# A change to a kernel

A Trainium2 kernel in raw Bass. Each change is traced through the code before it is run; then its result is given, and at the end why.

## The inputs

The reference program's inputs, by name, type and shape:

~~~text
L0_attn_x: float32 [8, 512, 128]
L0_attn_Wq: float32 [128, 128]
L0_attn_bq: float32 [128]
L0_attn_Wdown: float32 [128, 32]
L0_attn_bdown: float32 [32]
L0_attn_Wup: float32 [32, 256]
L0_attn_bup: float32 [256]
L0_attn_Wout: float32 [128, 128]
L0_attn_bout: float32 [128]
L0_ffn_ln1_weight: float32 [128]
L0_ffn_ln1_bias: float32 [128]
L0_ffn_ln2_weight: float32 [128]
L0_ffn_ln2_bias: float32 [128]
L0_ffn_qkv_weight: float32 [192, 128]
L0_ffn_proj_weight: float32 [128, 128]
L0_ffn_router_weight: float32 [128, 8]
L0_ffn_moe_w1: float32 [8, 128, 256]
L0_ffn_moe_w2: float32 [8, 256, 128]
~~~

## The kernel

This version passes the check below. Parts that the changes do not touch are left out, as marked.

~~~python
from contextlib import ExitStack
import numpy as np
import concourse.bass as bass
from concourse import mybir
F32 = mybir.dt.float32
BF16 = mybir.dt.bfloat16
U32 = mybir.dt.uint32
ALU = mybir.AluOpType
ACT = mybir.ActivationFunctionType
AX_X = mybir.AxisListType.X
P = 128
S, T, D = 8, 512, 128
TT = T // P
NT = S * TT
H, HD = 16, 8
LAT = 32
G, QH = 4, 4
GW = (QH + 2) * HD
QKV = G * GW
E, FF, TOPK = 8, 256, 2
FH = FF // P
CAP = int(np.ceil(S * T * TOPK / E * 1.25))
CT = CAP // P
SLOTS = E * CAP
HALVES = NT * E // P
EPS = 1e-5
SCALE = float(1.0 / np.sqrt(np.float32(HD)))
NEG = -3.0e38
TURNS = [(kind, int(h), g) for kind, h in ("z0", "z1", "z2", "x0", "z3", "b0", "x1", "b1", "x2", "x3", "b2", "b3") for g in range(2)]
PIECES = [("qkv", h, j) for h in range(TT) for j in reversed(range(S // 2))]
PIECE_BANK, VALUE_BANK, SUM_BANK = 2, 3, 4
PROJ_GROUPS = [(5, 0, 3), (6, 3, 6), (7, 6, 8)]
PQ = D + E
ZQ = QKV + E
# ... lines 35 to 46 stand in the diff
OUT_AFTER = {0: 1, 2: 2, 3: 3, 6: 4}
POOL_GATES = S - 1
TAIL_BANKS, PE_ROWS = 4, 6
LAST_TURNED, LAST_OUT = (6, 0), (2, 3)
# ... lines 51 to 57 stand in the diff
        def ps(name, shape, dt=F32):
            return ctx.enter_context(nc.psum_tensor(name, shape, dt))
        def sem(name):
            return ctx.enter_context(nc.semaphore(name))
        def room(of, at, *shape):
            n = int(np.prod(shape))
            names = [f"a{k}" for k in range(len(shape))]
            return of[:, at:at + n].rearrange(f"p ({' '.join(names)}) -> p {' '.join(names)}", **dict(zip(names, shape)))
        first = dict(identf=identf, ln1w=ln1w, wqkv=wqkv, ln1b=ln1b, wrouter=wrouter, ln2w=ln2w)
        later = dict(wdown=wdown, bdown=bdown, wq=wq, bq=bq, wupk=wupk, wupv=wupv, wproj=wproj, ln2b=ln2b,
                     wout=wout, bout=bout.rearrange("(o d) -> o d", o=1), ones1=ones1, rev8=rev8, ebase=ebase, dump=dump, tri=tri, allones=allones, earlier=earlier)
        sizes = dict(identf=[P, P], ln1w=[P, 1], ln1b=[P, 1], wqkv=[P, QKV], wdown=[P, LAT], bdown=[LAT, 1], wq=[P, D], bq=[1, D],
                     wupk=[LAT + 1, D], wupv=[LAT + 1, D], wproj=[P, D],
                     ln2w=[P, 1], ln2b=[P, 1], wrouter=[P, E], wout=[P, D], bout=[1, D], ones1=[1, P], rev8=[P, E], ebase=[P, E],
                     dump=[P, TOPK * NT], tri=[P, P], allones=[P, P], earlier=[P, HALVES * NT * E])
        wx = sb("wx", [P, 4, D])
        parts = dict(wq=wx[:, 0, :], wupk=wx[0:LAT + 1, 1, :], wupv=wx[0:LAT + 1, 2, :], bq=wx[0:1, 3, :])
        C = {n: parts[n] if n in parts else sb("c_" + n, sizes[n], BF16 if n in ("tri", "allones", "earlier") else F32) for n in [*first, *later]}
        wz = sb("wz", [P, ZQ])
        keep = sb("keep", [P, 1])
        router = sb("router", [P, 2 * E])
        m33 = sb("m33", [LAT + 1, P])
        eps = sb("eps", [P, 2])
        xn_all = sb("xn_all", [P, TT, S, D])
        rows_all = sb("rows_all", [P, TT * S * ROW])
        block_q = room(rows_all, 0, TT, G, S, QH * HD)
        block_kv = sb("block_kv", [P, TT, S, ZQ - D])
        q_copy = room(block_kv[:].rearrange("p a s c -> p (a s c)"), 0, S, 2 * D)
        z2x = room(rows_all, 0, TT, S, ROW)
        xr = room(rows_all, 0, S, TT, D)
        qkv_h = sb("qkv_h", [P, 3, S, TT * D])
        k_all, v_all = qkv_h[:, 1], qkv_h[:, 2]
# ... lines 90 to 96 stand in the diff
        stat = sb("stat", [P, NT, 6])
        rows_of = "mean spread dev dev_z inv inv_z off off_z dif sq ratio mean2 dev2 inv2 off2".split()
        mom = sb("mom", [P, len(rows_of), NT])
        flat = sb("flat", [P, 8 * CAP])
        zb = room(flat, 0, 2, S, D)
        wpx = room(flat, 10064, PQ)
        zT = room(flat, 2048, 2, S * P)
        bT = room(flat, 4096, S * P)
        block_out = room(flat, 5120, 2, S, D)
        less0, only0 = room(flat, 7168, P), room(flat, 7296, P)
        wqkv_s, router_s = room(flat, 7424, QKV), room(flat, 7616, E)
        spread2, spread2b, wprojT = room(flat, 7680, P), room(flat, 7808, P), room(flat, 7936, P)
        rlog = room(flat, 8064, NT, E)
        rtmp = room(flat, 8320, NT, E)
        xe = room(flat, 0, 2, CT, ROW)
        xeT = room(flat, 2 * CT * ROW, CAP)
        hT = room(flat, 2 * CT * ROW + CAP, FH, CAP)
        ye = room(flat, 2 * CT * ROW + 3 * CAP, 2, CT, D)
        w1_sb = room(flat, 2 * CT * ROW + 5 * CAP, 2, FF)
        w2_sb = room(flat, 2 * CT * ROW + 5 * CAP + 2 * FF, 2, FH, D)
        yg = room(flat, 0, S, TT, TOPK, D)
        aoT = sb("aoT", [P, T])
        def score_pair(s, p):
            return prodA if (s, p) <= (PE_SCORES, 0) else prodC
# ... lines 121 to 125 left out
        def from_key(kind, par, t):
            at = (t * S - t * (t - 1) // 2) * QH * HD
            return room(prod, (2 * kind + par) * 2 * UNIT, 2, UNIT)[:, :, at:at + (S - t) * QH * HD]
        grid = 2 * S * S * QH
        sc = score[:].rearrange("p l m -> p (l m)")[:, 0:grid].rearrange("p (l m t) -> p l m t", l=2, t=S)
        sc2 = [score[:].rearrange("p l m -> p (l m)")[:, (1 + i) * grid:(2 + i) * grid].rearrange("p (l m t) -> p l m t", l=2, t=S) for i in range(2)]
        ssum = [hsum[:, i, :].rearrange("p (l m) -> p l m", l=2) for i in range(2)]
        logit = sb("logit", [P, NT, E])
        best = sb("best", [P, TOPK, NT])
        onehot = room(flat, 2048, TOPK, NT, E)
        place = room(flat, 2560, NT, E)
        kept = room(flat, 2816, NT, E)
        placed = room(flat, 3072, TOPK, NT, E)
        tmp1 = sb("tmp1", [P, NT])
        slot = sb("slot", [P, TOPK, NT])
# ... lines 141 to 148 stand in the diff
        banks = ps("banks", [P, 8 * T])
        bank = [banks[:, i * T:(i + 1) * T] for i in range(8)]
        smax = bank[VALUE_BANK][:, S * G * HD:S * G * HD + 2 * S * QH].rearrange("p (l m) -> p l m", l=2)
        names = """first_in consts_in filled folds_made scaled_made wz_ready wz_kept lat_ready lat_kept wx_ready wx_kept
            router_made turned_w_kept router_ready router_kept wpx_kept
# ... lines 154 to 160 stand in the diff
        W = {n: sem(n) for n in names}
        x_in = [sem(f"x_in{i}") for i in range(TT)]
        w_in, ye_out, y_out = ([sem(f"{n}{i}") for i in range(2)] for n in ("w_in", "ye_out", "y_out"))
# ... lines 164 to 166 left out
        def wait_past(eng, name, count):
            if count > 0:
                eng.wait_ge(W[name] if isinstance(name, str) else name, count)
        n_first, n_consts = 16 * len(first), 16 * len(later)
        chunks = [(i, min(T, CAP - i)) for i in range(0, CAP, T)]
        assert len(chunks) == 3
        PARTS = 3 + 3 * FH + 3
        def mrow(name, h, end=None):
            return mom[:, rows_of.index(name), h * S:(end or h + 1) * S]
        def turn_of(kind, h, g):
            k = TURNS.index((kind, h, g))
            return k + 1, bank[k % 2]
        def piece_of(kind, i, j):
            k = PIECES.index((kind, i, j))
# ... lines 181 to 187 left out
        def block_value(h, par, t):
            return block_kv[:, h, t, 2 * par * 2 * HD:2 * (par + 1) * 2 * HD].rearrange("p (l w) -> p l w", l=2)[:, :, HD:]
        def head_outside(s):
# ... lines 191 to 197 stand in the diff
            return eng.tensor_tensor(dst.rearrange("p (h g d) -> p h g d", h=H, g=H),
                                     (bank[Q_BANK[s]][:, at] if q is None else q).rearrange("p (h d) -> p h d", d=HD).unsqueeze(2).broadcast_to([P, H, H, HD]),
                                     k_all[:, s, at].rearrange("p (g d) -> p g d", d=HD).unsqueeze(1).broadcast_to([P, H, H, HD]), ALU.mult)
        def pv_product(eng, s, a):
            p = score[:, s % 2, a * H * H:(a + 1) * H * H].rearrange("p (h g) -> p h g", g=H)
            v = bank[V_BANK[s]][:, a * D:(a + 1) * D]
            if head_outside(s):
                return eng.tensor_tensor(value_pair(s, a // 2)[:, a % 2, :].rearrange("p (h g d) -> p h g d", g=H, h=H),
                                         p.unsqueeze(3).broadcast_to([P, H, H, HD]),
                                         v.rearrange("p (g d) -> p g d", g=H).unsqueeze(1).broadcast_to([P, H, H, HD]), ALU.mult)
            return eng.tensor_tensor(value_pair(s, a // 2)[:, a % 2, :].rearrange("p (h d g) -> p h d g", g=H, h=H),
                                     p.unsqueeze(2).broadcast_to([P, H, HD, H]),
                                     v.rearrange("p (d g) -> p d g", g=H).unsqueeze(1).broadcast_to([P, H, HD, H]), ALU.mult)
        @block.sync
        def _(sp):
            def load_x(h):
                sp.dma_start(xn_all[:, h], x.rearrange("s (a p) d -> p a s d", p=P)[:, h]).then_inc(x_in[h], 16)
            load_x(0)
            for n, src in first.items():
                sp.dma_start(C[n][:], src).then_inc(W["first_in"], 16)
            for h in range(1, TT):
# ... lines 219 to 237 stand in the diff
            sp.wait_ge(W["index_done"], 1)
            sp.wait_ge(W["scattered"], 16 * NT * TOPK)
            load_rows(0)
            load_rows(1)
            sp.dma_start(xr, x.rearrange("s (a p) d -> p (s a) d", p=P).rearrange("p (s a) d -> p s a d", a=TT)).then_inc(W["tail_in"], 16)
            for e in range(E - 2):
                sp.wait_ge(W["part_kept"], PARTS * e + 3)
                sp.wait_ge(W["told"], e + 1)
                load_rows(e + 2)
                sp.wait_ge(W["part_ready"], PARTS * (e + 1))
                load_weights(e + 2)
            for par in range(2):
                sp.wait_ge(ye_out[par], 16 * CT * (E // 2))
            for s in range(S):
                sp.dma_start(yg[:, s].rearrange("p a k d -> p a (k d)"),
                             expert_d[1 + s * T * TOPK:1 + (s + 1) * T * TOPK, :].rearrange("(a p k) d -> p a (k d)", p=P, k=TOPK)).then_inc(moe_in[s], 16)
            for s in range(POOL_GATES):
                sp.wait_ge(W["pool_res"], s + 1)
                sp.dma_start(out[s].rearrange("(a p) d -> p a d", p=P), xr[:, s]).then_inc(y_out[s % 2], 16)
            for p in range(2):
                sp.wait_ge(W["res_done"], p + 1)
                sp.dma_start(out[S - 1].rearrange("(a p) d -> p a d", p=P)[:, 2 * p:2 * p + 2], xr[:, S - 1, 2 * p:2 * p + 2]).then_inc(y_out[1], 16)
            sp.wait_ge(y_out[0], 16 * (S // 2))
            sp.wait_ge(y_out[1], 16 * (S // 2 + 1))
# ... lines 262 to 268 stand in the diff
            V.memset(m33[LAT:LAT + 1], 0.0).then_inc(W["filled"], 1)
            V.memset(only0, 0.0)
            dve.wait_ge(W["filled"], 1)
            V.memset(m33[LAT:LAT + 1, 0:1], 1.0)
            V.memset(sc, NEG).then_inc(W["filled"], 1)
            count = {"moments": 0, "route": 0, "own": 0, "q_read": 0, "v_read": 0, "pool_read": 0}
# ... lines 275 to 283 left out
            def spreads(h, end, mean, dev, done):
# ... lines 285 to 292 left out
                V.scalar_tensor_tensor(dev, dif, float(D // 4), sq, ALU.mult, ALU.add).then_inc(W[done], 1)
            def scales(h, end, nth):
                dve.wait_ge(W["dev_done"], nth)
                at = rows_of.index("inv")
# ... lines 297 to 300 left out
                V.scalar_tensor_tensor(mrow("off_z", h, end), mrow("mean", h, end), -1.0, mrow("inv_z", h, end), ALU.mult, ALU.mult).then_inc(W["off_done"], 1)
# ... lines 302 to 313 left out
            def fold():
                dve.wait_ge(W["first_in"], n_first)
                V.tensor_scalar(keep[:], C["identf"][:, 0:1], -1.0, 1.0, ALU.mult, ALU.add)
                V.tensor_copy(only0[:, 0:1], C["ln1b"][:])
                V.tensor_scalar(less0, C["identf"][:], C["identf"][:, 0:1], None, ALU.subtract).then_inc(W["folds_made"], 1)
# ... lines 319 to 332 left out
            def scores_of_unit(u):
# ... lines 334 to 342 left out
                V.tensor_reduce(smax, sc, AX_X, ALU.max).then_inc(W["s_max"], 1)
                dve.wait_ge(W["s_max"], u + 1)
                V.tensor_tensor(sc2[par], sc, smax.unsqueeze(3).broadcast_to([P, 2, S * QH, S]), ALU.subtract).then_inc(W["s_diff"], 1)
            def values_of_unit(u):
# ... lines 347 to 349 left out
                V.tensor_reduce(ssum[par], sc2[par], AX_X, ALU.add).then_inc(W["s_sum"], 1)
# ... lines 351 to 360 left out
            def keep_unit(u):
# ... lines 362 to 366 left out
                for l in range(2):
                    at = (2 * par + l) * QH * HD
# ... lines 369 to 372 left out
            def step(ins):
                link("route", ins)
            by_token = lambda v, h, end: v.rearrange("p (s a) e -> p a s e", a=TT)[:, h:end]
            token_row = lambda v, h, end: v.rearrange("p (s a) -> p a s", a=TT)[:, h:end]
            def residual(h):
                dve.wait_ge(W["piece_kept"], piece_of("qkv", h, 0)[0])
                J = slice(h * S, (h + 1) * S)
                V.tensor_tensor(rlog[:, J], block_kv[:, h, :, QKV - D:], mrow("ratio", h).unsqueeze(2).broadcast_to([P, S, E]), ALU.mult).then_inc(W["row_of_logits"], 1)
# ... lines 381 to 400 left out
            def choices(h, end, nth):
# ... lines 402 to 404 left out
                V.scalar_tensor_tensor(mrow("off2", h, end), mrow("mean2", h, end), -1.0, mrow("inv2", h, end), ALU.mult, ALU.mult).then_inc(W["off2_done"], 1)
# ... lines 406 to 422 left out
                V.tensor_tensor(by_token(mask16[:], h, end), by_token(onehot[:, 0], h, end), by_token(onehot[:, 1], h, end), ALU.add).then_inc(W["mask_done"], 1)
# ... lines 424 to 432 left out
            dve.wait_ge(W["consts_in"], n_consts)
            V.tensor_scalar(ebase1[:], C["ebase"][:], 1.0, None, ALU.add)
            residual(TT - 2)
            spreads(0, TT - 1, "mean2", "dev2", "spread2_done")
# ... lines 437 to 440 left out
            dump = C["dump"][:].rearrange("p (k n) -> p k n", k=TOPK)
            residual(TT - 1)
            spreads(TT - 1, TT, "mean2", "dev2", "spread2_done")
# ... lines 444 to 454 stand in the diff
            step(V.reciprocal(gate[:, 0, :], tmp1[:]))
            V.tensor_copy(z2x[:, :, :, 0], gates[:, 0])
            V.tensor_tensor(z2x[:, :, :, ROW - 2], gates[:, 1], gates[:, 0], ALU.mult)
            dve.wait_ge(W["pos_ready"], 1)
            pos = bank[0][:, 0:NT * E].rearrange("p (n e) -> p n e", e=E)
            flat_ne = lambda v: v.rearrange("p k n e -> p k (n e)")
            step(V.tensor_tensor(place, pos, each(ebase1[:], NT), ALU.add))
# ... lines 462 to 467 stand in the diff
            V.scalar_tensor_tensor(scatter_at[:], slot[:], -1.0, behind, ALU.add, ALU.add).then_inc(W["index_done"], 1)
            def own(ins):
                link("own", ins)
            def pairs(s, p):
                dve.wait_ge(W["q_ready"], s + 1)
                dve.wait_ge(W["k_kept"], s + 1)
                if s in POOL_SCORES and p == 1:
                    n = list(POOL_SCORES).index(s)
                    dve.wait_ge(W["pool_made"], n + 1)
# ... lines 477 to 487 stand in the diff
                link("q_read", m)
                own(V.tensor_reduce(score[:, s % 2, 2 * p * H * H:2 * (p + 1) * H * H], score_pair(s, p).rearrange("p l (m d) -> p (l m) d", d=HD), AX_X, ALU.add))
# ... lines 490 to 503 stand in the diff
                own(V.tensor_reduce(hmax[:, s % 2], src, AX_X, ALU.max))
                V.tensor_tensor(src, src, hmax[:, s % 2].unsqueeze(2).broadcast_to([P, TT * H, H]), ALU.subtract).then_inc(W["row_diff"], 1)
            def totals(s):
                dve.wait_ge(W["row_exp"], s + 1)
                own(V.tensor_reduce(hsum[:, s % 2], rows(score[:, s % 2]), AX_X, ALU.add))
                own(V.reciprocal(hsum[:, s % 2], hsum[:, s % 2]))
            def values(s, p):
                dve.wait_ge(W["v_ready"], s + 1)
                if (s, p) == (0, 1):
                    dve.wait_ge(W["qk_summed"], 1)
# ... lines 514 to 524 left out
            def normalize_last(p):
                at = slice(2 * p * D, 2 * (p + 1) * D)
                V.tensor_tensor(k_all[:, S - 1, at].rearrange("p (m d) -> p m d", d=HD), k_all[:, S - 1, at].rearrange("p (m d) -> p m d", d=HD),
                                hsum[:, (S - 1) % 2, 2 * p * H:2 * (p + 1) * H].unsqueeze(2).broadcast_to([P, 2 * H, HD]), ALU.mult).then_inc(W["ao_done"], 1)
            def normalize(s):
                if s in PE_PV:
                    dve.wait_ge(W["pv_summed"], 2 * PE_PV.index(s) + 2)
                    src = head_bank(s)
                else:
                    src = k_all[:, s]
                V.tensor_tensor(k_all[:, s].rearrange("p (m d) -> p m d", d=HD), src.rearrange("p (m d) -> p m d", d=HD),
                                hsum[:, s % 2].unsqueeze(2).broadcast_to([P, TT * H, HD]), ALU.mult).then_inc(W["ao_done"], 1)
            def row_sum(s):
                dve.wait_ge(moe_in[s], 16)
                n = 2 * (s - PE_ROWS)
                V.tensor_tensor(yg[:, s, :, 0, :], yg[:, s, :, 0, :], yg[:, s, :, 1, :], ALU.add).then_inc(W["row_sum"], 1)
                dve.wait_ge(W["row_sum"], n + 1)
                V.tensor_tensor(yg[:, s, :, 0, :], yg[:, s, :, 0, :], xn_all[:, :, s, :], ALU.add).then_inc(W["row_sum"], 1)
            def gated_last(p):
                at = slice(2 * p * D, 2 * (p + 1) * D)
                dve.wait_ge(W["silu_done"], S)
                dve.wait_ge(W["attn_ready"], S + p)
                V.tensor_tensor(v_all[:, S - 1, at], v_all[:, S - 1, at], bank[LAST_OUT[p]][:, 0:2 * D], ALU.mult).then_inc(W["gate_done"], 1)
# ... lines 548 to 554 stand in the diff
            for s in range(S):
                if s < S - 1:
                    differences(s)
# ... lines 558 to 579 left out
        def _(pe):
            M = nc.tensor
# ... lines 582 to 593 left out
            M.matmul(bank[5][:, QKV:ZQ], less0, router_s, start=True, stop=True).then_inc(W["wz_ready"], 1)
# ... lines 595 to 614 left out
            pe.wait_ge(W["consts_in"], n_consts)
            M.matmul(bank[5][0:LAT, 0:D], C["wdown"][:], less0, start=True, stop=True)
            M.transpose(bank[5][:, D:2 * D], C["wproj"][:], C["identf"][:]).then_inc(W["lat_ready"], 1)
# ... lines 618 to 621 left out
            M.matmul(bank[6][:, 2 * D:3 * D], m33[:], C["wupv"][:], start=True, stop=True).then_inc(W["wx_ready"], 1)
# ... lines 623 to 626 left out
            M.matmul(bank[7][:, 2 * E:3 * E], wprojT, router_s, start=True, stop=True).then_inc(W["router_ready"], 1)
# ... lines 628 to 662 left out
            def q_read(s):
                pe.wait_ge(W["q_read"], sum(1 if i in POOL_SCORES else 2 for i in range(s + 1)))
# ... lines 665 to 678 left out
            def project_k(s):
# ... lines 680 to 682 left out
                wait_past(pe, "k_kept", s)
                project_heads(s, bank[OUT_BANK], 1).then_inc(W["k_ready"], 1)
# ... lines 685 to 689 left out
            def project_v(s):
# ... lines 691 to 698 left out
                else:
                    pe.wait_ge(W["tot_kept"], 1)
# ... lines 701 to 729 left out
            pe.wait_ge(W["mask_done"], 2)
# ... lines 731 to 734 left out
            i.then_inc(W["tot_ready"], 1)
            M.matmul(bank[0][:, 0:NT * E], C["tri"][:], mask, start=True, stop=False)
            pe.wait_ge(W["tot_kept"], 1)
# ... lines 738 to 740 left out
            i.then_inc(W["pos_ready"], 1)
            def expert(e):
                par = e % 2
                def free(k):
                    if PARTS * e + k >= BANKS:
                        pe.wait_ge(W["part_kept"], PARTS * e + k - BANKS + 1)
                    return bank[k % BANKS]
                for q in range(3):
                    dst = free(q)
                    pe.wait_ge(xe_in[3 * par + q], 16 * (e // 2 + 1))
                    for a in range(4 * q, min(4 * q + 4, CT)):
                        i = M.transpose(dst[:, (a % 4) * P:(a % 4 + 1) * P], xe[:, par, a, 2:2 + D], C["identf"][:])
                    i.then_inc(W["part_ready"], 1)
                pe.wait_ge(w_in[par], 32 * (e // 2 + 1))
                for f in range(FH):
                    for m, (at, n) in enumerate(chunks):
                        dst = free(3 + 3 * f + m)
                        pe.wait_ge(W["part_kept"], PARTS * e + m + 1)
                        M.matmul(dst[:, 0:n], w1_sb[:, par, f * P:(f + 1) * P], xeT[:, at:at + n],
                                 start=True, stop=True).then_inc(W["part_ready"], 1)
                for q in range(3):
                    dst = free(3 + 3 * FH + q)
                    pe.wait_ge(W["part_kept"], PARTS * e + 3 + 3 * (FH - 1) + q + 1)
                    for a in range(4 * q, min(4 * q + 4, CT)):
                        for f in range(FH):
# ... lines 766 to 776 stand in the diff
                pe.wait_ge(W["pv_made"], 2 * n + p + 1)
                if s < S // 2:
                    wait_past(pe, "ao_done", PE_PV[n - 1] + 1 if n else 0)
                else:
                    q_read(S - 1)
                for g in range(H):
                    i = M.matmul(head_bank(s)[:, 2 * p * D:2 * (p + 1) * D].rearrange("p (a h d) -> p a h d", a=2, h=H), C["identf"][:],
                                 value_pair(s, p).rearrange("p a (h g d) -> p g a h d", g=H, h=H)[:, g], start=(g == 0), stop=(g == H - 1))
                i.then_inc(W["pv_summed"], 1)
            def attention_out(s):
                pe.wait_ge(W["ao_done"], s + 1 if s < S - 2 else S)
                wait_past(pe, "attn_done", s)
                for a in range(TT):
                    i = M.transpose(bank[OUT_BANK][:, a * P:(a + 1) * P], k_all[:, s, a * D:(a + 1) * D], C["identf"][:])
# ... lines 791 to 804 left out
            def last_bias(p):
                M.matmul(bank[LAST_OUT[p]][:, 0:2 * D].rearrange("p (a d) -> p a d", a=2), C["ones1"][:], C["bout"][:].unsqueeze(1).broadcast_to([1, 2, D]), start=True, stop=False)
            def attention_out_last(p):
                pe.wait_ge(W["ao_done"], S + p)
                for a in range(2):
                    i = M.transpose(bank[LAST_TURNED[p]][:, a * P:(a + 1) * P], k_all[:, S - 1, (2 * p + a) * D:(2 * p + a + 1) * D], C["identf"][:])
                i.then_inc(W["ao_ready"], 1)
                pe.wait_ge(W["aoT_done"], S + p)
                for a in range(2):
                    i = M.matmul(bank[LAST_OUT[p]][:, a * D:(a + 1) * D], aoT[:, (2 * p + a) * P:(2 * p + a + 1) * P], C["wout"][:], start=False, stop=(a == 1))
                i.then_inc(W["attn_ready"], 1)
            project_v(1)
            for s in range(1, S):
                project_k(s)
            project_q(2)
# ... lines 820 to 827 stand in the diff
            project_q(4)
            pe.wait_ge(W["row_diff"], PE_SCORES + 1)
            attention_out(0)
            sum_values(1, 0)
            sum_values(1, 1)
            pe.wait_ge(W["index_done"], 1)
            q_read(2)
# ... lines 835 to 852 left out
            pe.wait_ge(W["part_kept"], PARTS * E)
# ... lines 854 to 873 left out
        def _(act):
# ... lines 875 to 888 left out
            def keep_turned(kind, h, g, dst):
                k, src = turn_of(kind, h, g)
                act.wait_ge(W["turned"], k)
                A.copy(dst[:, g * T:(g + 1) * T], src[:]).then_inc(W["turn_kept"], 1)
# ... lines 893 to 897 left out
            def keep_qkv(h, pieces):
                for j in pieces:
                    k, src = piece_of("qkv", h, j)
                    act.wait_ge(W["piece_ready"], k)
                    two = src[:, 0:2 * ZQ].rearrange("p (a c) -> p a c", a=2)
                    A.copy(block_q[:, h, :, 2 * j:2 * j + 2, :].rearrange("p g a c -> p a g c"), two[:, :, 0:D].rearrange("p a (g c) -> p a g c", g=G))
                    A.copy(block_kv[:, h, 2 * j:2 * j + 2, :], two[:, :, D:]).then_inc(W["piece_kept"], 1)
            def keep_normed(h):
                for g in range(2):
                    k, src = turn_of("x", h, g)
                    act.wait_ge(W["turned"], k)
                    A.activation(v_all[:, g * TT:(g + 1) * TT, h * D:(h + 1) * D], src[:].rearrange("p (s d) -> p s d", s=TT), ACT.Identity,
                                 bias=C["identf"][:, 0:1], scale=keep[:]).then_inc(W["turn_kept"], 1)
            def keep_block(h):
                wait_past(act, "proj_ready", 3 * h)
                for g in range(2):
# ... lines 914 to 924 stand in the diff
            def place_values(h):
                act.wait_ge(W["piece_kept"], piece_of("qkv", h, 0)[0])
                wait_past(act, "pv_prod", 2 * h)
                A.copy(bank[VALUE_BANK][:, 0:S * G * HD].rearrange("p (s g d) -> p s g d", s=S, g=G),
                       block_kv[:, h, :, 0:QKV - D].rearrange("p s (g w) -> p s g w", g=G)[:, :, :, HD:]).then_inc(W["v_placed"], 1)
            def exponentials_of_unit(u):
                act.wait_ge(W["s_diff"], u + 1)
                A.activation(sc2[u % 2], sc2[u % 2], ACT.Exp, scale=SCALE).then_inc(W["s_exp"], 1)
            def second_roots(h, end, nth):
                act.wait_ge(W["spread2_done"], nth)
                A.activation(mrow("dev2", h, end), mrow("dev2", h, end), ACT.Sqrt, bias=eps[:, 0:1], scale=1.0 / D).then_inc(W["dev2_done"], 1)
            def rows_of_slots(h):
                act.wait_ge(W["off2_done"], 1 if h < TT - 1 else 2)
                act.wait_ge(W["qk_prod"], 2 * TT * S)
                for s in range(S):
                    i = A.activation(z2x[:, h, s, 2:2 + D], xn_all[:, h, s, :], ACT.Identity, bias=mrow("off2", h)[:, s:s + 1], scale=mrow("inv2", h)[:, s:s + 1])
                i.then_inc(W["z2_done"], 1)
            def first_roots(h, end, nth):
                act.wait_ge(W["spread_done"], nth)
                A.activation(mrow("dev_z", h, end), mrow("spread", h, end), ACT.Sqrt, bias=eps[:, 1:2], scale=(1.0 + EPS) / D)
                A.activation(mrow("dev", h, end), mrow("spread", h, end), ACT.Sqrt, bias=eps[:, 0:1], scale=1.0 / D).then_inc(W["dev_done"], 1)
# ... lines 946 to 949 left out
            A.activation(router_s, C["wrouter"][:], ACT.Copy, scale=C["ln2w"][:]).then_inc(W["scaled_made"], 1)
# ... lines 951 to 954 left out
            A.copy(wz[:, QKV:], bank[5][:, QKV:ZQ]).then_inc(W["wz_kept"], 1)
# ... lines 956 to 969 left out
            act.wait_ge(W["consts_in"], n_consts)
            act.wait_ge(W["lat_ready"], 1)
            A.copy(m33[0:LAT, 1:], bank[5][0:LAT, 1:D])
            A.copy(m33[0:LAT, 0:1], C["bdown"][:]).then_inc(W["lat_kept"], 1)
            A.activation(spread2, C["identf"][:], ACT.Identity, bias=C["ln2w"][:], scale=0.0)
            A.activation(spread2b, C["identf"][:], ACT.Identity, bias=C["ln2b"][:], scale=0.0).then_inc(W["router_made"], 1)
            A.copy(wprojT, bank[5][:, D:2 * D]).then_inc(W["turned_w_kept"], 1)
# ... lines 977 to 980 left out
            A.copy(wx[:, 3, :].rearrange("p (g d) -> p g d", d=HD), three[:, 2].rearrange("p (d g) -> p g d", d=HD)).then_inc(W["wx_kept"], 1)
            act.wait_ge(W["router_ready"], 1)
            A.copy(router[:], bank[7][:, 0:2 * E]).then_inc(W["router_kept"], 1)
            A.copy(wpx[:, D:], bank[7][:, 2 * E:3 * E]).then_inc(W["wpx_kept"], 1)
# ... lines 985 to 1014 left out
            act.wait_ge(W["tot_ready"], 1)
            A.copy(tot16[:], bank[1][:, 0:NT * E]).then_inc(W["tot_kept"], 1)
            act.wait_ge(W["diff_done"], 1)
            A.activation(gate[:, 1, :], tmp1[:], ACT.Exp).then_inc(W["route_exp"], 1)
            def exponentials(s):
                act.wait_ge(W["row_diff"], s + 1)
                A.activation(score[:, s % 2, :], score[:, s % 2, :], ACT.Exp, scale=SCALE).then_inc(W["row_exp"], 1)
            def expert(e):
                par = e % 2
                wait_past(act, "part_ready", PARTS * e)
                for m, (at, n) in enumerate(chunks):
                    act.wait_ge(W["part_ready"], PARTS * e + m + 1)
                    A.activation(xeT[:, at:at + n], bank[m % BANKS][:, 0:n], ACT.Identity, bias=C["ln2b"][:], scale=C["ln2w"][:]).then_inc(W["part_kept"], 1)
                for f in range(FH):
                    for m, (at, n) in enumerate(chunks):
                        k = 3 + 3 * f + m
                        act.wait_ge(W["part_ready"], PARTS * e + k + 1)
                        A.activation(hT[:, f, at:at + n], bank[k % BANKS][:, 0:n], ACT.Gelu_apprx_tanh).then_inc(W["part_kept"], 1)
                if e in EXPONENTIAL_WITHIN:
                    exponentials(EXPONENTIAL_WITHIN[e])
                act.wait_ge(W["gate_known"], e + 1)
                wait_past(act, ye_out[par], 16 * CT * (e // 2))
                for q in range(3):
# ... lines 1038 to 1044 stand in the diff
                wait_past(act, "attn_ready", s)
                A.copy(aoT[:], bank[OUT_BANK]).then_inc(W["aoT_done"], 1)
                act.wait_ge(W["attn_ready"], s + 1)
                A.copy(k_all[:, s, :], bank[OUT_BANK]).then_inc(W["attn_done"], 1)
            def keep_attention_last(p):
                act.wait_ge(W["ao_ready"], S + p)
                act.wait_ge(W["attn_ready"], S - 1)
                A.copy(aoT[:, 2 * p * P:2 * (p + 1) * P], bank[LAST_TURNED[p]][:, 0:2 * P]).then_inc(W["aoT_done"], 1)
# ... lines 1053 to 1086 left out
            keep_attention_last(0)
            gates(S - 1)
            keep_attention_last(1)
# ... lines 1090 to 1095 stand in the diff
                q = block_q[:, h, 2 * par:2 * par + 2].rearrange("p l s (q d) -> p l (s q) d", d=HD)
                for t in reversed(range(S)):
                    pool.wait_ge(W["piece_kept"], piece_of("qkv", h, t // 2)[0])
                    Q.tensor_tensor(from_key(0, par, t).rearrange("p l (m d) -> p l m d", d=HD), q[:, :, t * QH:],
                                    block_key(h, par, t).unsqueeze(2).broadcast_to([P, 2, (S - t) * QH, HD]), ALU.mult).then_inc(W["qk_prod"], 1)
            for u in range(2 * TT):
                key_products(u)
            def score_products(s):
                n = list(POOL_SCORES).index(s)
                pool.wait_ge(W["k_kept"], s + 1)
                pool.wait_ge(W["q_copied"], n + 1)
                wait_past(pool, "pool_read", n)
# ... lines 1108 to 1114 stand in the diff
                    for s in [i for i, after in POOL_SCORES.items() if after < 0]:
                        score_products(s)
                pool.wait_ge(W["z2_done"], h + 1)
                for s in range(S):
                    n = s * TT + h
                    for k, part in enumerate((FIRST, SECOND)):
# ... lines 1121 to 1142 stand in the diff
                if e + 1 < E:
# ... lines 1144 to 1153 stand in the diff
                pool.wait_ge(W["silu_done"], s + 1)
                pool.wait_ge(W["attn_done"], s + 1)
                Q.tensor_tensor(v_all[:, s, :], v_all[:, s, :], k_all[:, s, :], ALU.mult).then_inc(W["pool_gate"], 1)
                pool.wait_ge(W["pool_gate"], s + 1)
                Q.tensor_tensor(xr[:, s], xr[:, s], v_all[:, s, :].rearrange("p (a d) -> p a d", a=TT), ALU.add).then_inc(W["pool_res"], 1)
def kernel(L0_attn_x, L0_attn_Wq, L0_attn_bq, L0_attn_Wdown, L0_attn_bdown, L0_attn_Wup, L0_attn_bup, L0_attn_Wout,
# ... lines 1160 to 1164 left out
    wup = np.concatenate([np.asarray(L0_attn_Wup), np.asarray(L0_attn_bup)[None]]).reshape(LAT + 1, H, 2, HD)
    col = lambda v: np.asarray(v).reshape(-1, 1)
    own = np.ascontiguousarray
# ... lines 1168 to 1172 left out
    arrays = dict(
# ... lines 1174 to 1180 left out
        identf=np.eye(P, dtype=np.float32), ones1=np.ones((1, P), np.float32),
        earlier=own(np.kron(np.triu(np.ones((NT, NT), np.float32), 1), np.eye(E, dtype=np.float32))
                    .reshape(HALVES, P, NT * E).transpose(1, 0, 2)).reshape(P, -1).astype(bf16),
# ... lines 1184 to 1186 left out
        dump=(SLOTS + TOPK * token + np.arange(TOPK)[None, :, None]).reshape(P, -1).astype(np.float32),
# ... lines 1188 to 1194 left out
~~~

## The check

Each version is built for the chip and then run in the instruction-level simulator with its race detector on. The run must end, and the outputs must be finite and agree with the reference within bounds. A version can fail by a data race, a semaphore race, a deadlock, NaN or inf, wrong values, a read of memory that it has not written, or a refusal by the build. The simulator fills memory that was never written with NaN and refuses most reads of bytes that still belong to an earlier tile.

## Change 1, to the kernel above

~~~diff
--- before.py
+++ after.py
@@ -35,12 +35,14 @@
 PE_PV = [0, 1, 2, 6]
 Q_BANK = (2, 3, 2, 5, 3, 5, 3, 5)
 V_BANK = (4, 1, 4, 4, 6, 4, 6, 4)
-PE_SCORES, SCORE_BANK = 1, (0, 7)
+PE_SCORES, SCORE_BANK = 1, 0
 POOL_SCORES = {3: -1, 4: 0, 5: 1, 6: 3}
 BANKS = 3
 HEAD_BANK, LATE_HEAD_BANK, OUT_BANK = 6, 5, 7
+ORDER = [i // 2 + i % 2 * (E // 2) for i in range(E)]
 ROW = D + 4
 FIRST, SECOND = slice(0, D + 2), slice(2, ROW)
+FIRST_EMPTY = 3
 EXPONENTIAL_AFTER = {0: 3, 2: 4}
 EXPONENTIAL_WITHIN = {5: 5}
 COPY_AFTER = {0: 5, 2: 6}
@@ -51,7 +53,7 @@
 def build(nc, x, wq, bq, wdown, bdown, wupk, wupv, wout, bout, ln1w, ln1b, ln2w, ln2b,
           wqkv, wproj, wrouter, w1, w2, cos, sin, identf, ones1, tri, allones, rev8, ebase, dump, earlier, out):
     slots_d = nc.dram_tensor("slot_rows", (SLOTS + S * T * TOPK, ROW), F32, kind="Internal").ap()
-    expert_d = nc.dram_tensor("expert_rows", (SLOTS + TOPK * CAP, D), F32, kind="Internal").ap()
+    expert_d = nc.dram_tensor("expert_rows", (SLOTS + TOPK * CAP + FIRST_EMPTY, D), F32, kind="Internal").ap()
     with ExitStack() as ctx:
         def sb(name, shape, dt=F32):
             return ctx.enter_context(nc.sbuf_tensor(name, shape, dt))
@@ -90,7 +92,7 @@
         pool_prod = room(qkv_h[:, 0].rearrange("p s c -> p (s c)"), 0, 2, H * H * HD)
         prod = sb("prod", [P, 6 * H * H * HD])
         prodA, prodB, prodC = (room(prod, i * 2 * H * H * HD, 2, H * H * HD) for i in range(3))
-        zeros = room(prodC[:, 1, :], 0, 1, ROW)
+        empty = room(prod, 12288 - 2 * CT * ROW, 2, CT, ROW)
         score = sb("score", [P, 2, TT * H * H])
         hmax = sb("hmax", [P, 2, TT * H])
         hsum = sb("hsum", [P, 2, TT * H])
@@ -141,8 +143,7 @@
         other = sb("other", [P, TOPK, NT])
         gate = sb("gate", [P, TOPK, NT])
         ebase1 = sb("ebase1", [P, E])
-        gate_e, to_e, none_e = sb("gate_e", [P, 2, CT]), sb("to_e", [P, 2, CT]), sb("none_e", [P, 2, CT])
-        to_at = sb("to_at", [P, 2, CT], U32)
+        gate_e, to_e, to_at = sb("gate_e", [P, 3, CT]), sb("to_e", [P, 3, CT]), sb("to_at", [P, 3, CT], U32)
         tot16 = sb("tot16", [P, NT * E], BF16)
         mask16 = sb("mask16", [P, NT, E], BF16)
         scatter_at = sb("scatter_at", [P, TOPK, NT], U32)
@@ -154,7 +155,7 @@
             moments spread_done dev_done off_done zb_done zb_part xn_done turned turn_kept piece_ready piece_kept ratio_done
             qk_prod qk_score s_max s_diff s_exp s_sum s_rsum v_placed pv_prod pv_ready unit_kept
             proj_ready h1_done proj_read spread2_done dev2_done off2_done z2_done row_of_logits
-            route diff_done route_exp mask_done tot_ready tot_kept pos_ready index_done zero_done zero_out zero_rows scattered
+            route diff_done route_exp mask_done tot_ready tot_kept pos_ready index_done empty_clear empty_made zero_out zero_rows scattered
             q_ready q_read k_ready k_kept v_ready v_read q_copied pool_made pool_read qk_summed own row_diff row_exp pv_made pv_summed ao_done ao_ready aoT_done attn_ready attn_done
             part_ready part_kept told gate_known to_known
             tail_in tail_sum row_sum silu_done gate_done res_done pool_gate pool_res""".split()
@@ -191,7 +192,7 @@
             return s in PE_PV
         def qk_product(eng, dst, s, a, q=None):
             at = slice(a * D, (a + 1) * D)
-            if s == PE_SCORES:
+            if s == PE_SCORES and a < 2:
                 return eng.tensor_tensor(dst.rearrange("p (d h g) -> p d h g", h=H, g=H),
                                          bank[Q_BANK[s]][:, at].rearrange("p (h d) -> p d h", d=HD).unsqueeze(3).broadcast_to([P, HD, H, H]),
                                          k_all[:, s, at].rearrange("p (d g) -> p d g", d=HD).unsqueeze(2).broadcast_to([P, HD, H, H]), ALU.mult)
@@ -219,19 +220,20 @@
                 load_x(h)
             for n, src in later.items():
                 sp.dma_start(C[n][:], src).then_inc(W["consts_in"], 16)
-            sp.wait_ge(W["zero_done"], 1)
-            for k in range(CT):
-                sp.dma_start(slots_d[k * E * P:(k + 1) * E * P, :].rearrange("(p a) d -> p a d", p=P),
-                             zeros.broadcast_to([P, E, ROW])).then_inc(W["zero_out"], 16)
+            sp.wait_ge(W["empty_made"], 1)
+            for par in range(2):
+                for a in range(CT):
+                    sp.dma_start(slots_d[0:SLOTS, :].rearrange("(r e a p) d -> p r a e d", r=2, a=CT, p=P)[:, par, a],
+                                 empty[:, par, a:a + 1, :].broadcast_to([P, E // 2, ROW])).then_inc(W["zero_out"], 16)
             for s in range(S):
                 sp.dma_start(expert_d[1 + s * E * P:1 + (s + 1) * E * P, :].rearrange("(p a) d -> p a d", p=P),
-                             zeros[:, :, 0:D].broadcast_to([P, E, D])).then_inc(W["zero_rows"], 16)
+                             empty[:, 0, 0:1, 2:2 + D].broadcast_to([P, E, D])).then_inc(W["zero_rows"], 16)
             def load_weights(e):
-                sp.dma_start(w1_sb[:, e % 2], w1[e]).then_inc(w_in[e % 2], 16)
-                sp.dma_start(w2_sb[:, e % 2], w2[e].rearrange("(f p) d -> p f d", p=P)).then_inc(w_in[e % 2], 16)
+                sp.dma_start(w1_sb[:, e % 2], w1[ORDER[e]]).then_inc(w_in[e % 2], 16)
+                sp.dma_start(w2_sb[:, e % 2], w2[ORDER[e]].rearrange("(f p) d -> p f d", p=P)).then_inc(w_in[e % 2], 16)
             def load_rows(e):
                 for q, (at, n) in enumerate(chunks):
-                    sp.dma_start(xe[:, e % 2, at // P:(at + n) // P], slots_d[e * CAP + at:e * CAP + at + n, :]
+                    sp.dma_start(xe[:, e % 2, at // P:(at + n) // P], slots_d[ORDER[e] * CAP + at:ORDER[e] * CAP + at + n, :]
                                  .rearrange("(a p) d -> p a d", p=P)).then_inc(xe_in[3 * (e % 2) + q], 16)
             load_weights(0)
             load_weights(1)
@@ -262,7 +264,6 @@
         @block.vector
         def _(dve):
             V = nc.vector
-            V.memset(zeros, 0.0).then_inc(W["zero_done"], 1)
             V.memset(eps[:, 0:1], EPS)
             V.memset(eps[:, 1:2], EPS * EPS)
             V.memset(zb[:, :, :, 0:1], 1.0)
@@ -444,11 +445,14 @@
             dve.wait_ge(W["spread2_done"], 2)
             centred(TT - 1, TT)
             choices(TT - 1, TT, 2)
+            less = mrow("dev2", 0, TT).rearrange("p (a s) -> p a s", s=S)
+            of_end = tmp1[:].rearrange("p (a s) -> p a s", s=S)
+            step(V.scalar_tensor_tensor(less, of_end, 2.0 * CAP, token_row(dump[:, 1], 0, TT), ALU.mult, ALU.subtract))
+            step(V.scalar_tensor_tensor(less, of_end, float(E // 2), less, ALU.is_le, ALU.add))
             V.tensor_tensor(tmp1[:], mrow("sq", 0, TT), mrow("dif", 0, TT), ALU.subtract).then_inc(W["diff_done"], 1)
             dve.wait_ge(W["z2_done"], 1)
             told = [z2x[:, :, :, c].rearrange("p a s -> p a s") for c in (1, ROW - 1)]
-            for k in range(TOPK):
-                i = V.tensor_scalar(told[k], token_row(dump[:, k], 0, TT), float(1 - SLOTS), None, ALU.add)
+            V.tensor_scalar(told[0], token_row(dump[:, 0], 0, TT), float(1 - SLOTS), None, ALU.add)
             dve.wait_ge(W["route_exp"], 1)
             gates = gate[:].rearrange("p k (a s) -> p k a s", s=S)
             step(V.tensor_scalar(tmp1[:], gate[:, 1, :], 1.0, None, ALU.add))
@@ -462,6 +466,7 @@
             step(V.scalar_tensor_tensor(kept, pos, float(CAP), place, ALU.is_lt, ALU.mult))
             step(V.tensor_tensor(flat_ne(placed), flat_ne(onehot), kept.rearrange("p n e -> p (n e)").unsqueeze(1).broadcast_to([P, TOPK, NT * E]), ALU.mult))
             step(V.tensor_reduce(slot[:], placed, AX_X, ALU.add))
+            V.scalar_tensor_tensor(told[1], token_row(slot[:, 1], 0, TT), -2.0, less, ALU.mult, ALU.subtract)
             step(V.tensor_scalar(other[:], slot[:], 0.0, None, ALU.is_equal))
             step(V.scalar_tensor_tensor(placed[:, 0, 0:TOPK * NT // E].rearrange("p n e -> p (n e)").rearrange("p (k n) -> p k n", k=TOPK), dump, 1.0, other[:], ALU.add, ALU.mult))
             behind = placed[:, 0, 0:TOPK * NT // E].rearrange("p n e -> p (n e)").rearrange("p (k n) -> p k n", k=TOPK)
@@ -477,11 +482,9 @@
                     link("pool_read", V.tensor_reduce(score[:, s % 2, 2 * p * H * H:], pool_prod.rearrange("p l (m d) -> p (l m) d", d=HD), AX_X, ALU.add))
                     return
                 wait_past(dve, "own", count["own"])
-                if s > PE_SCORES:
-                    dve.wait_ge(W["qk_summed"], 2)
                 for i in range(2):
                     m = qk_product(V, score_pair(s, p)[:, i, :], s, 2 * p + i)
-                if s == PE_SCORES:
+                if (s, p) == (PE_SCORES, 0):
                     m.then_inc(W["q_read"], 1)
                     count["q_read"] += 1
                     return
@@ -490,14 +493,14 @@
             rows = lambda v: v.rearrange("p (m g) -> p m g", g=H)
             def differences(s):
                 if s == PE_SCORES:
-                    dve.wait_ge(W["qk_summed"], 2)
                     half = TT * H // 2
-                    for p in range(2):
-                        i = V.tensor_reduce(hmax[:, s % 2, p * half:(p + 1) * half], rows(bank[SCORE_BANK[p]]), AX_X, ALU.max)
+                    parts = [(rows(bank[SCORE_BANK]), slice(0, half)), (rows(score[:, s % 2, half * H:]), slice(half, 2 * half))]
+                    dve.wait_ge(W["qk_summed"], 1)
+                    for src, at in parts:
+                        i = V.tensor_reduce(hmax[:, s % 2, at], src, AX_X, ALU.max)
                     own(i)
-                    for p in range(2):
-                        i = V.tensor_tensor(rows(score[:, s % 2, p * half * H:(p + 1) * half * H]), rows(bank[SCORE_BANK[p]]),
-                                            hmax[:, s % 2, p * half:(p + 1) * half].unsqueeze(2).broadcast_to([P, half, H]), ALU.subtract)
+                    for src, at in parts:
+                        i = V.tensor_tensor(rows(score[:, s % 2, at.start * H:at.stop * H]), src, hmax[:, s % 2, at].unsqueeze(2).broadcast_to([P, half, H]), ALU.subtract)
                     i.then_inc(W["row_diff"], 1)
                     return
                 src = rows(score[:, s % 2])
@@ -548,7 +551,7 @@
                 dve.wait_ge(W["gate_done"], p + 1)
                 dve.wait_ge(W["tail_in"], 16)
                 V.tensor_tensor(xr[:, S - 1, 2 * p:2 * p + 2], xr[:, S - 1, 2 * p:2 * p + 2], v_all[:, S - 1, at].rearrange("p (a d) -> p a d", a=2), ALU.add).then_inc(W["res_done"], 1)
-            dve.wait_ge(W["zero_out"], 16 * CT)
+            dve.wait_ge(W["zero_out"], 16 * 2 * CT)
             dve.wait_ge(W["zero_rows"], 16 * S)
             pairs(0, 0)
             pairs(0, 1)
@@ -766,11 +769,11 @@
                             i = M.matmul(dst[:, (a % 4) * P:(a % 4 + 1) * P], hT[:, f, a * P:(a + 1) * P],
                                          w2_sb[:, par, f, :], start=(f == 0), stop=(f == FH - 1))
                     i.then_inc(W["part_ready"], 1)
-            def sum_scores(p):
-                pe.wait_ge(W["q_read"], 2 * PE_SCORES + p + 1)
+            def sum_scores():
+                pe.wait_ge(W["q_read"], 2 * PE_SCORES + 1)
                 for d in range(HD):
-                    i = M.matmul(bank[SCORE_BANK[p]].rearrange("p (a m) -> p a m", a=2), C["identf"][:],
-                                 score_pair(PE_SCORES, p).rearrange("p a (d m) -> p d a m", d=HD)[:, d], start=(d == 0), stop=(d == HD - 1))
+                    i = M.matmul(bank[SCORE_BANK].rearrange("p (a m) -> p a m", a=2), C["identf"][:],
+                                 score_pair(PE_SCORES, 0).rearrange("p a (d m) -> p d a m", d=HD)[:, d], start=(d == 0), stop=(d == HD - 1))
                 i.then_inc(W["qk_summed"], 1)
             def sum_values(s, p):
                 n = PE_PV.index(s)
@@ -820,8 +823,7 @@
             project_q(3)
             pe.wait_ge(W["index_done"], 1)
             pe.wait_ge(W["k_kept"], S)
-            sum_scores(0)
-            sum_scores(1)
+            sum_scores()
             sum_values(0, 0)
             sum_values(0, 1)
             project_v(2)
@@ -914,11 +916,10 @@
                     keep_turned("b", h, g, bT)
             def keep_k(s):
                 act.wait_ge(W["k_ready"], s + 1)
-                if s == PE_SCORES:
-                    i = A.copy(k_all[:, s, :].rearrange("p (a d g) -> p a g d", a=TT, d=HD), bank[OUT_BANK].rearrange("p (a g d) -> p a g d", a=TT, d=HD))
-                else:
-                    i = A.copy(k_all[:, s, :], bank[OUT_BANK])
-                i.then_inc(W["k_kept"], 1)
+                own = 2 if s == PE_SCORES else 0
+                if own:
+                    A.copy(k_all[:, s, 0:own * D].rearrange("p (a d g) -> p a g d", a=own, d=HD), bank[OUT_BANK][:, 0:own * D].rearrange("p (a g d) -> p a g d", a=own, d=HD))
+                A.copy(k_all[:, s, own * D:], bank[OUT_BANK][:, own * D:]).then_inc(W["k_kept"], 1)
             def copy_q(s):
                 act.wait_ge(W["q_ready"], s + 1)
                 A.copy(q_copy[:, s], bank[Q_BANK[s]][:, 2 * D:]).then_inc(W["q_copied"], 1)
@@ -1038,7 +1039,7 @@
                     k = 3 + 3 * FH + q
                     act.wait_ge(W["part_ready"], PARTS * e + k + 1)
                     for a in range(4 * q, min(4 * q + 4, CT)):
-                        i = A.activation(ye[:, par, a, :], bank[k % BANKS][:, (a % 4) * D:(a % 4 + 1) * D], ACT.Copy, scale=gate_e[:, par, a:a + 1])
+                        i = A.activation(ye[:, par, a, :], bank[k % BANKS][:, (a % 4) * D:(a % 4 + 1) * D], ACT.Copy, scale=gate_e[:, e % 3, a:a + 1])
                     i.then_inc(W["part_kept"], 1)
             def keep_attention(s):
                 act.wait_ge(W["ao_ready"], s + 1)
@@ -1090,6 +1091,10 @@
         @block.gpsimd
         def _(pool):
             Q = nc.gpsimd
+            Q.memset(empty, 0.0).then_inc(W["empty_clear"], 1)
+            pool.wait_ge(W["consts_in"], n_consts)
+            pool.wait_ge(W["empty_clear"], 1)
+            Q.tensor_scalar(empty[:, :, :, 1], C["dump"][:].rearrange("p (k n) -> p k n", k=TOPK)[:, :, 0:CT], float(FIRST_EMPTY), None, ALU.add).then_inc(W["empty_made"], 1)
             def key_products(u):
                 h, par = u // 2, u % 2
                 wait_past(pool, "qk_score", u - 1)
@@ -1108,7 +1113,7 @@
                 for i in range(2):
                     m = qk_product(Q, pool_prod[:, i], s, 2 + i, q_copy[:, s, i * D:(i + 1) * D])
                 m.then_inc(W["pool_made"], 1)
-            pool.wait_ge(W["zero_out"], 16 * CT)
+            pool.wait_ge(W["zero_out"], 16 * 2 * CT)
             pool.wait_ge(W["index_done"], 1)
             for h in range(TT):
                 if h == TT // 2:
@@ -1121,22 +1126,16 @@
                         Q.indirect_dma_start(slots_d, bass.IndirectOffsetOnAxis(ap=scatter_at[:, k, n:n + 1], axis=0),
                                              z2x[:, h, s, part], None, element_offset=part.start).then_inc(W["scattered"], 16)
             def read_slots(e):
-                par = e % 2
+                par, at = e % 2, e % 3
                 for q in range(3):
                     pool.wait_ge(xe_in[3 * par + q], 16 * (e // 2 + 1))
-                wait_past(pool, "part_kept", PARTS * (e - 1))
-                wait_past(pool, ye_out[par], 16 * CT * (e // 2))
-                Q.tensor_tensor(gate_e[:, par], xe[:, par, :, 0], xe[:, par, :, ROW - 2], ALU.add).then_inc(W["gate_known"], 1)
-                Q.tensor_tensor(to_e[:, par], xe[:, par, :, 1], xe[:, par, :, ROW - 1], ALU.add).then_inc(W["told"], 1)
+                if e >= 3:
+                    pool.wait_ge(W["part_kept"], PARTS * (e - 2))
+                    pool.wait_ge(ye_out[(e - 3) % 2], 16 * CT * ((e - 3) // 2 + 1))
+                Q.tensor_tensor(gate_e[:, at], xe[:, par, :, 0], xe[:, par, :, ROW - 2], ALU.add).then_inc(W["gate_known"], 1)
+                Q.tensor_tensor(to_e[:, at], xe[:, par, :, 1], xe[:, par, :, ROW - 1], ALU.add).then_inc(W["told"], 1)
                 pool.wait_ge(W["told"], e + 1)
-                Q.tensor_scalar(none_e[:, par], to_e[:, par], 0.0, None, ALU.is_equal).then_inc(W["to_known"], 1)
-                pool.wait_ge(W["to_known"], 4 * e + 1)
-                Q.tensor_tensor(none_e[:, par], none_e[:, par], C["dump"][:, par * NT:par * NT + CT], ALU.mult).then_inc(W["to_known"], 1)
-                pool.wait_ge(W["to_known"], 4 * e + 2)
-                Q.tensor_tensor(to_e[:, par], to_e[:, par], none_e[:, par], ALU.add).then_inc(W["to_known"], 1)
-                pool.wait_ge(W["to_known"], 4 * e + 3)
-                Q.tensor_copy(to_at[:, par], to_e[:, par]).then_inc(W["to_known"], 1)
-                pool.wait_ge(W["to_known"], 4 * e + 4)
+                Q.tensor_copy(to_at[:, at], to_e[:, at]).then_inc(W["to_known"], 1)
             pool.wait_ge(W["zero_rows"], 16 * S)
             read_slots(0)
             for e in range(E):
@@ -1144,10 +1143,12 @@
                     read_slots(e + 1)
                 for s in [i for i, after in POOL_SCORES.items() if after == e]:
                     score_products(s)
+                pool.wait_ge(W["to_known"], e + 1)
+                wait_past(pool, ye_out[e % 2], 16 * CT * (e // 2))
                 for a in range(CT):
                     if a % 4 == 0:
                         pool.wait_ge(W["part_kept"], PARTS * e + 3 + 3 * FH + a // 4 + 1)
-                    Q.indirect_dma_start(expert_d, bass.IndirectOffsetOnAxis(ap=to_at[:, e % 2, a:a + 1], axis=0),
+                    Q.indirect_dma_start(expert_d, bass.IndirectOffsetOnAxis(ap=to_at[:, e % 3, a:a + 1], axis=0),
                                          ye[:, e % 2, a, :], None).then_inc(ye_out[e % 2], 16)
             pool.wait_ge(W["tail_in"], 16)
             for s in range(POOL_GATES):
~~~

### Trace

1. Hunks in order.
- Constants: `SCORE_BANK` becomes 0 alone; new `ORDER` and `FIRST_EMPTY = 3`.
- `expert_d` gains 3 rows. `zeros` becomes `empty`, in `prod`.
- `gate_e`, `to_e`, `to_at` get 3 slots; `none_e` goes. `zero_done` becomes `empty_clear` and `empty_made`.
- `qk_product` and `keep_k` permute only halves a < 2 for s = 1.
- SP fills `slots_d` with 20 DMAs, takes zero rows from `empty`, and loads weights and rows by `ORDER`.
- DVE loses the memset, gains `less` and a new `told[1]`, and changes `pairs`, `differences` and the `zero_out` count.
- PE has one `sum_scores()`. ACT scales by `gate_e[:, e % 3]`.
- Pool makes `empty`; `read_slots` and the scatter change.

2. Place of `empty`. CAP = 1280, CT = 10, ROW = 132, so it takes 2640 floats, 9648..12287 of `prod`. `from_key` with kind and par 0 or 1 ends at 8·UNIT. The triangle of keys holds 36·32 = 1152 floats, so UNIT = 1152 gives an end of 9216, below 9648; UNIT's own line is left out. Score pair 0 uses prodA, 0..4095. prodC (8192..12287) overlaps `empty`, but DVE waits `zero_out` 320 and `zero_rows` 128 before `pairs(0, 0)`. No collision is found.

3. Making `empty`. Pool memsets, waits `consts_in` and `empty_clear` 1, then writes column 1. The Trainium skill's GPSIMD page says consecutive Pool instructions are no barrier between cores; the semaphore wait is present. The operand is [P,2,10] in SBUF on both sides. SP waits `empty_made` after it has issued all the constant loads, so Pool's wait on those loads makes no cycle.

4. The fill. `(r e a p)` with r=2, a=10, p=128 leaves e=4; `[:, par, a]` is [P,4,132], matching the broadcast source. 2·10 DMAs of 16 give 320, and both waiters ask for `16 * 2 * CT` = 320. Every row below 10240 is written. Its column 1 holds SLOTS + 2(128a+p) + par + 3, and all other columns are 0. The zero rows use columns 2..129, all zero; 8·1024 rows cover 1..8192.

5. Are indices in bounds? With token = 128n + p, the largest empty target is SLOTS + 2·1279 + 1 + 3 = SLOTS + 2562. `expert_d` has SLOTS + 2563 rows, so the last index just fits. Real rows 1..8192 stay clear of it.

6. Does `told[1]` give the right row? FIRST overwrites column 1 with 1 + 2·token and column 131 stays 0, so the sum is right. SECOND leaves column 1 at E = SLOTS + 2c + r + 3, with c the place in the expert. The target is 2·token + 2. With slot = 1280e + 1 + c, the needed value is −2·slot − (SLOTS − 2·token − 1 + r − 2560e).
The code has `less` = 2560·of_end − (SLOTS + 2·token + 1) + (of_end ≤ 4). With of_end = 8 − e, 2560·8 = 2·SLOTS, so `less` = SLOTS − 2·token − 1 + r − 2560e. This matches exactly, and r = 1 holds for e ≥ 4. All integers are below 2^24. That `tmp1` holds 8 − e of the second choice depends on the unseen part of `choices` and on `rev8`; it is the one unverified premise.

7. Order around `less`. Both `less` instructions go through `step`, then `tmp1` is overwritten by the gate difference. `dev2` is scratch by then: its consumer `inv2` has its own row. `told[1]` follows the `step` on `slot`; `index_done` comes on a later DVE instruction, and Pool scatters only after that. ACT's `z2x` writes touch columns 2..129, never 131. An overflowing token has slot 0, goes to a dump row that no expert loads, and its row of `expert_d` stays zero.

8. `ORDER` is 0,4,1,5,2,6,3,7, so loop parity equals r. Could two scatters meet in the empty rows? Opposite parities differ in the last bit of 2c + r. Equal parities are ordered by `wait_past(pool, ye_out[e % 2], 16 * CT * (e // 2))`: at e=2 it is 160, at e=7 it is 480. Weights and rows both index by `ORDER`.

9. Three slots. At e=3 `read_slots` waits `PARTS * 1`, so ACT has finished `gate_e[:, 0]` of expert 0, and `ye_out[0]` 160, so the indices of expert 0 are consumed. At e=5 it waits `PARTS * 3` and `ye_out[0]` 320, which is expert 2. At e=7: `PARTS * 5` and `ye_out[0]` 480, expert 4. These scatters are already issued, since `read_slots(e)` runs in iteration e−1. `to_known` now rises by 1 per expert; the scatter waits e + 1. `to_at` reads `to_e` after `told` e + 1. `load_rows(e + 2)` still waits `told` and `PARTS * e + 3`. No cycle appears: expert e needs `gate_known` e + 1, whose own waits concern expert e−3 and loads already permitted, and which stands in Pool's queue behind iteration e−2.

10. Scores of s = 1. `keep_k` copies columns 0..255 permuted and 256..511 plain; the increment is on the second copy, and ScalarE is strict FIFO by the skill's TensorE page. `qk_product` with a = 0,1 uses (d h g); a = 2,3 the plain (h g d), which the ordinary reduce over d expects. `pairs(1, 0)` increments `q_read` to 3, and `sum_scores` waits 3. `pairs(1, 1)` links it to 4, which `q_read(1)` on PE asks.

11. Removed wait on `qk_summed` 2. It guarded prodC against PE reads. Now PE reads only prodA for scores, and prodC's reader is DVE's own reduce, followed by `own`; the next `pairs` waits `own`. prodA's guard in `values(0, 1)`, `qk_summed` 1, is still reached by the single increment.

12. `differences(1)`: bank 0 is [P,32,16] and `score[:, 1, 512:]` is [P,32,16]; the `hmax` slices are 0..31 and 32..63. The bank half waits `qk_summed` 1, the other half was written under `own`. Each subtraction has at most one PSUM tensor. Writing the score half earlier meets nothing: `sc2[1]` ends at float 1536, where that half begins. PE does not reach `attention_out(0)` before `row_diff` 2, and bank 7 has simply lost a user.

13. Space. The large tiles add to 192000 bytes per partition, the small printed ones to about 16000, and the slot tiles now take 360 against 320: about 208360 plus padding, against about 212,800 usable (about 208 KiB). The growth is 40 bytes and fits, unless unseen tiles fill the rest.

14. Weighing. No fault was met. The riskiest new access is the scatter through `to_at[:, e % 3]` to targets built as E + `told[1]`. The algebra of step 6 closes its values, the 3 added rows close its bounds, and the `ye_out` wait closes its order. The remaining doubt is the unseen content of `tmp1` and value of UNIT. The forecast is a pass.

Verdict before the run: it passes the check (chance of passing: 82 in 100).

### Result

The version passed the check. It also gave the right result on a Trainium2 chip.

## Why change 1 passed

A near version failed with a data race:

~~~text
RaceCondition: Single-core race (core 0)
WRITE(expert_rows) without proper synchronization with prior op WRITE(expert_rows) that updates ye_out0 to 112, but this WRITE only waited on ye_out0 >= 0. Both are SDMA packets (numbered per (queue, engine) ring, over the whole run, in the order their producers registered them): prior is packet #70 on SWDGE queue 0 (qPoolDynamic) engine 8; current is packet #80 on SWDGE queue 0 (qPoolDynamic) engine 8: same ring (engine 8), but no packet from #70 up to (not including) #80 carries DMB or WB, and a bit on the later packet itself orders nothing before it. Remedy: DMB or WB on the earlier packet  [cut]
[cut]
~~~

From that version to this one (the hunks that bear on the fault; 2 others are left out):

~~~diff
--- before.py
+++ after.py
@@ -40,4 +40,5 @@
 BANKS = 3
 HEAD_BANK, LATE_HEAD_BANK, OUT_BANK = 6, 5, 7
+ORDER = [i // 2 + i % 2 * (E // 2) for i in range(E)]
 ROW = D + 4
 FIRST, SECOND = slice(0, D + 2), slice(2, ROW)
@@ -92,5 +93,5 @@
         prod = sb("prod", [P, 6 * H * H * HD])
         prodA, prodB, prodC = (room(prod, i * 2 * H * H * HD, 2, H * H * HD) for i in range(3))
-        empty = room(prodC[:, 1, :], 0, CT, ROW)
+        empty = room(prod, 12288 - 2 * CT * ROW, 2, CT, ROW)
         score = sb("score", [P, 2, TT * H * H])
         hmax = sb("hmax", [P, 2, TT * H])
@@ -221,16 +222,17 @@
                 sp.dma_start(C[n][:], src).then_inc(W["consts_in"], 16)
             sp.wait_ge(W["empty_made"], 1)
-            for a in range(CT):
-                sp.dma_start(slots_d[0:SLOTS, :].rearrange("(e a p) d -> p a e d", a=CT, p=P)[:, a],
-                             empty[:, a:a + 1, :].broadcast_to([P, E, ROW])).then_inc(W["zero_out"], 16)
+            for par in range(2):
+                for a in range(CT):
+                    sp.dma_start(slots_d[0:SLOTS, :].rearrange("(r e a p) d -> p r a e d", r=2, a=CT, p=P)[:, par, a],
+                                 empty[:, par, a:a + 1, :].broadcast_to([P, E // 2, ROW])).then_inc(W["zero_out"], 16)
             for s in range(S):
                 sp.dma_start(expert_d[1 + s * E * P:1 + (s + 1) * E * P, :].rearrange("(p a) d -> p a d", p=P),
-                             empty[:, 0:1, 2:2 + D].broadcast_to([P, E, D])).then_inc(W["zero_rows"], 16)
+                             empty[:, 0, 0:1, 2:2 + D].broadcast_to([P, E, D])).then_inc(W["zero_rows"], 16)
             def load_weights(e):
-                sp.dma_start(w1_sb[:, e % 2], w1[e]).then_inc(w_in[e % 2], 16)
-                sp.dma_start(w2_sb[:, e % 2], w2[e].rearrange("(f p) d -> p f d", p=P)).then_inc(w_in[e % 2], 16)
+                sp.dma_start(w1_sb[:, e % 2], w1[ORDER[e]]).then_inc(w_in[e % 2], 16)
+                sp.dma_start(w2_sb[:, e % 2], w2[ORDER[e]].rearrange("(f p) d -> p f d", p=P)).then_inc(w_in[e % 2], 16)
             def load_rows(e):
                 for q, (at, n) in enumerate(chunks):
-                    sp.dma_start(xe[:, e % 2, at // P:(at + n) // P], slots_d[e * CAP + at:e * CAP + at + n, :]
+                    sp.dma_start(xe[:, e % 2, at // P:(at + n) // P], slots_d[ORDER[e] * CAP + at:ORDER[e] * CAP + at + n, :]
                                  .rearrange("(a p) d -> p a d", p=P)).then_inc(xe_in[3 * (e % 2) + q], 16)
             load_weights(0)
@@ -444,6 +446,8 @@
             centred(TT - 1, TT)
             choices(TT - 1, TT, 2)
-            second = mrow("dev2", 0, TT).rearrange("p (a s) -> p a s", s=S)
-            step(V.scalar_tensor_tensor(second, tmp1[:].rearrange("p (a s) -> p a s", s=S), -2.0 * CAP, token_row(dump[:, 1], 0, TT), ALU.mult, ALU.add))
+            less = mrow("dev2", 0, TT).rearrange("p (a s) -> p a s", s=S)
+            of_end = tmp1[:].rearrange("p (a s) -> p a s", s=S)
+            step(V.scalar_tensor_tensor(less, of_end, 2.0 * CAP, token_row(dump[:, 1], 0, TT), ALU.mult, ALU.subtract))
+            step(V.scalar_tensor_tensor(less, of_end, float(E // 2), less, ALU.is_le, ALU.add))
             V.tensor_tensor(tmp1[:], mrow("sq", 0, TT), mrow("dif", 0, TT), ALU.subtract).then_inc(W["diff_done"], 1)
             dve.wait_ge(W["z2_done"], 1)
@@ -463,5 +467,5 @@
             step(V.tensor_tensor(flat_ne(placed), flat_ne(onehot), kept.rearrange("p n e -> p (n e)").unsqueeze(1).broadcast_to([P, TOPK, NT * E]), ALU.mult))
             step(V.tensor_reduce(slot[:], placed, AX_X, ALU.add))
-            V.scalar_tensor_tensor(told[1], token_row(slot[:, 1], 0, TT), -2.0, second, ALU.mult, ALU.add)
+            V.scalar_tensor_tensor(told[1], token_row(slot[:, 1], 0, TT), -2.0, less, ALU.mult, ALU.subtract)
             step(V.tensor_scalar(other[:], slot[:], 0.0, None, ALU.is_equal))
             step(V.scalar_tensor_tensor(placed[:, 0, 0:TOPK * NT // E].rearrange("p n e -> p (n e)").rearrange("p (k n) -> p k n", k=TOPK), dump, 1.0, other[:], ALU.add, ALU.mult))
@@ -1091,5 +1095,5 @@
             pool.wait_ge(W["consts_in"], n_consts)
             pool.wait_ge(W["empty_clear"], 1)
-            Q.tensor_scalar(empty[:, :, 1], C["dump"][:, 0:CT], float(FIRST_EMPTY), None, ALU.add).then_inc(W["empty_made"], 1)
+            Q.tensor_scalar(empty[:, :, :, 1], C["dump"][:].rearrange("p (k n) -> p k n", k=TOPK)[:, :, 0:CT], float(FIRST_EMPTY), None, ALU.add).then_inc(W["empty_made"], 1)
             def key_products(u):
                 h, par = u // 2, u % 2
@@ -1141,4 +1145,5 @@
                     score_products(s)
                 pool.wait_ge(W["to_known"], e + 1)
+                wait_past(pool, ye_out[e % 2], 16 * CT * (e // 2))
                 for a in range(CT):
                     if a % 4 == 0:
~~~

The easiest place to break is the scatter of `ye` into `expert_d`, because every empty slot also writes a row. The near version filled column 1 from `C["dump"][:, 0:CT]` for all experts, so place c gave the same spare row in each.

Its message fits that. `ye_out0` at 112 is 7·16, the seventh scatter of expert 0. If each DMA is one packet on that ring, 64 row scatters precede it, so #70 is a = 6 of expert 0 and #80 is likely a = 6 of expert 1. Expert 1 waits on nothing of `ye_out0`.

Here `empty[:, par, a:a + 1, :]` gives each half of the experts its own column 1, SLOTS + 2c + r + 3, and `ORDER` = 0,4,1,5,2,6,3,7 makes loop parity equal r. Neighbouring experts therefore differ in the row's last bit. Experts of one parity are ordered by `wait_past(pool, ye_out[e % 2], 16 * CT * (e // 2))`; ACT's wait on `ye_out[par]`, reaching Pool through `part_kept`, also orders them. The new `less`, with `ALU.is_le`, removes r again, so real second choices still reach 2·token + 2.

The rule comes from the message and the Trainium skill's DMA page: sharing a ring, with no DMB or WB on the earlier packet or those between, does not order a later write after an earlier write.

The trace in hindsight. The forecast was right. Step 8 decided it: opposite parities get different spare rows and equal parities wait 160 to 480 on `ye_out`. Step 6 shows that the row correction cancels r. 

Step 6 rested on the unseen content of `tmp1` and step 2 on the unseen UNIT. The right values and the absence of a reported race bear both out for this run. Step 13's total of 208360 bytes counts only the printed tiles; the build settles that the kernel fits. Step 11 relied on left-out `values` lines for prodA. Whether the Pool wait on `ye_out` is needed beside ACT's is not run.

To carry over. When unused slots of an indirect scatter are sent to spare DRAM rows, check that any two scatters that can be in flight together have disjoint spare rows or a completion wait between them, even on one queue.
